# A change to a kernel

A Trainium2 kernel in raw Bass. Each change is traced through the code before it is run; then its result is given, and at the end why.

## The inputs

From the reference program:

~~~python
kernel_name = 'mk_gnn_ffn_d1_gnn_r8_b538a9'
_drawn_inputs = setup_inputs
def setup_inputs(seed: int=0):
    np.random.seed(seed)
    _w = jnp.asarray
    def _rec_inputs():
        import jax
        import jax.numpy as jnp
        _gk = jax.random.key(seed)
        x = -6.415e-05 + 1 * jax.random.normal(jax.random.fold_in(_gk, 1), (2500, 512), jnp.float32)
        src = jax.random.randint(jax.random.fold_in(_gk, 2), (80000,), 0, 2500, jnp.int32)
        dst = jax.random.randint(jax.random.fold_in(_gk, 3), (80000,), 0, 2500, jnp.int32)
        _o = jnp.argsort(dst, stable=True)
        src = src[_o]
        dst = dst[_o]
        return (x, src, dst)
    x, src, dst = _rec_inputs()
    def _L0_gnn_setup():
        import jax, jax.numpy as jnp
        import numpy as np
        N_NODES = 2500
        key = jax.random.key(seed)
        ks = jax.random.split(key, 6)
        d = 512
        E = 80000
        x = jax.random.normal(ks[0], (N_NODES, d), dtype=jnp.float32)
        edge_index = jax.random.randint(ks[1], (2, E), 0, N_NODES, dtype=jnp.int64)
        s = 1.0 / np.sqrt(d)
        W1 = jax.random.uniform(ks[2], (d, d), jnp.float32, -s, s)
        b1 = jax.random.uniform(ks[3], (d,), jnp.float32, -s, s)
        W2 = jax.random.uniform(ks[4], (d, d), jnp.float32, -s, s)
        b2 = jax.random.uniform(ks[5], (d,), jnp.float32, -s, s)
        return {'x': x, 'edge_index': edge_index, 'W1': W1, 'b1': b1, 'W2': W2, 'b2': b2}
    _L0_gnn_all = _L0_gnn_setup()
    _L0_gnn_in = {k: v for k, v in _L0_gnn_all.items() if k in ('W1', 'b1', 'W2', 'b2')}
    del _L0_gnn_all
    def _L0_ffn_setup():
        import jax, jax.numpy as jnp
        import numpy as np
        B, L, D, H, E, K = (8, 1024, 512, 256, 8, 2)
        SCALE = 0.02
        key = jax.random.key(seed)
        ks = jax.random.split(key, 6)
        return {'x': jax.random.normal(ks[0], (B, L, D), dtype=jnp.float32), 'Wg': jax.random.normal(ks[1], (D, E), dtype=jnp.float32) * SCALE, 'W1': jax.random.normal(ks[2], (E, D, H), dtype=jnp.float32) * SCALE, 'b1': jax.random.normal(ks[3], (E, H), dtype=jnp.float32) * SCALE, 'W2': jax.random.normal(ks[4], (E, H, D), dtype=jnp.float32) * SCALE, 'b2': jax.random.normal(ks[5], (E, D), dtype=jnp.float32) * SCALE}
    _L0_ffn_all = _L0_ffn_setup()
    _L0_ffn_in = {k: v for k, v in _L0_ffn_all.items() if k in ('Wg', 'W1', 'b1', 'W2', 'b2')}
    del _L0_ffn_all
    return {'x': x, 'src': src, 'dst': dst, 'L0_gnn_W1': _L0_gnn_in['W1'], 'L0_gnn_b1': _L0_gnn_in['b1'], 'L0_gnn_W2': _L0_gnn_in['W2'], 'L0_gnn_b2': _L0_gnn_in['b2'], 'L0_ffn_Wg': _L0_ffn_in['Wg'], 'L0_ffn_W1': _L0_ffn_in['W1'], 'L0_ffn_b1': _L0_ffn_in['b1'], 'L0_ffn_W2': _L0_ffn_in['W2'], 'L0_ffn_b2': _L0_ffn_in['b2']}
def setup_inputs(seed=0):
    import zlib
    import numpy as np
    out = dict(_drawn_inputs(seed))
    spreads = {}
    factors = {'L0_gnn_b1': 8.0, 'L0_gnn_b2': 3.601, 'L0_ffn_b1': 36.336, 'L0_ffn_b2': 6.562}
    for name, (base, spread) in spreads.items():
        noise = np.random.default_rng([zlib.crc32(name.encode()), seed]).standard_normal(out[name].shape)
        drawn = base * np.exp(spread * noise) if base else spread * noise
        out[name] = jnp.asarray(drawn.astype(out[name].dtype))
    for name, factor in factors.items():
        out[name] = (out[name] * factor).astype(out[name].dtype)
    return out
~~~

## The kernel

This version passes the check below. Parts that the changes do not touch are left out, as marked.

~~~python
from contextlib import ExitStack
import concourse.bass as bass
from concourse import mybir
F32 = mybir.dt.float32
F32R = mybir.dt.float32r
F16 = mybir.dt.float16
BF16 = mybir.dt.bfloat16
I32 = mybir.dt.int32
U32 = mybir.dt.uint32
ALU = mybir.AluOpType
ACT = mybir.ActivationFunctionType
AX = mybir.AxisListType
N, D, E = 2500, 512, 80000
P = 125
T = N // P
KC = D // 128
CH = 128
NCH = E // CH
CPP = NCH // P
W = 20
NW = N // W
MW = W * T
HW = W // 2
MH = MW // 2
KS = 4
SL = 2 * KS
FULL = 255
ROWS = 640
G = 5
GN = N // G
WG = NW // G
PARTS = 5
WP = WG // PARTS
TP = T // PARTS
LOOK = 3
RING = 4
NE, H, HC = 8, 256, 2
B = 256
NB = (2 * N + NE * (B - 1)) // B
MOST = -(-N // B)
SPREAD = 8
NT = 2 * (NB + 1)
CUTS = (slice(0, 112), slice(112, P))
FAR = -1.0e4
EPS = 1e-5
ROUND = 12582912.0
def gnn_moe(nc, x, src, dst, gW1, gb1, gW2, gb2, Wg, eW1, eb1, eW2, eb2, out):
    ctx = ExitStack()
    with ctx:
        def sem(name):
            return ctx.enter_context(nc.semaphore(name))
        def allocator(stack):
            return lambda name, shape, dt: stack.enter_context(nc.sbuf_tensor(name, shape, dt))
        edge_rows = nc.dram_tensor("edge_rows", [ROWS, 2 * CH], F32).ap()
        spans_d = nc.dram_tensor("spans_d", [2, NCH], F32).ap()
        x2_d = nc.dram_tensor("x2_d", [N, D], F32).ap()
        xt_d = nc.dram_tensor("xt_d", [N, D], F32).ap()
        y_d = nc.dram_tensor("y_d", [NB * B, D], F32).ap()
        range_d = nc.dram_tensor("range_d", [1, 2 * NW + 1], I32).ap()
        counts_d = nc.dram_tensor("counts_d", [2, 128, T, N], BF16).ap()
# ... lines 61 to 72 left out
        sb = allocator(graph)
# ... lines 74 to 89 left out
        hot_key = sb("hot_key", [128, RING, SL, MH], F16)
        hot_lo = sb("hot_lo", [128, RING, SL, 128], F16)
# ... lines 92 to 102 left out
        sb = allocator(early)
# ... lines 104 to 130 left out
        sb = allocator(late)
# ... lines 132 to 143 left out
        sb = allocator(ffn)
# ... lines 145 to 149 left out
        for e in range(NE):
            for name, tensors, shape in (("w1_hi", w1_hi, [128, KC, H]), ("w1_lo", w1_lo, [128, KC, H]),
                                         ("w2_hi", w2_hi, [128, HC, D]), ("w2_lo", w2_lo, [128, HC, D])):
                tensors.append(sb(f"{name}_{e}", shape, F32R))
        eb1_col = sb("eb1_col", [128, NE * HC], F32)
        eb2_sb = sb("eb2_sb", [NE, D], F32)
        dest_i = sb("dest_i", [P, 2 * T], I32)
        token_i = sb("token_i", [128, NT], I32)
        expert_i = sb("expert_i", [1, NB], I32)
        end_i = sb("end_i", [1, NE], I32)
# ... lines 160 to 167 left out
        sb = allocator(route)
        before = sb("before", [P, P], F16)
        ones16 = sb("ones16", [P, P], F16)
        topf = sb("topf", [P, 2, T], F32)
        either = sb("either", [P, T, NE], F16)
        goes_on = sb("goes_on", [P, NE, T], F32)
        tile_count = sb("tile_count", [P, NE, T], F32)
        count_up = sb("count_up", [P, NE, T], F32)
        slot_of = sb("slot_of", [P, NE, T], F32)
        blocks = sb("blocks", [P, NE], F32)
        block_end = sb("block_end", [P, NE], F32)
        block_base = sb("block_base", [P, NE], F32)
        picked = sb("picked", [P, 2, T, NE], F32)
        dest = sb("dest", [P, 2 * T], F32)
        dest_tile = sb("dest_tile", [P, 2 * T], F32)
        dest_tile16 = sb("dest_tile16", [P, 2 * T], F16)
        dest_row = sb("dest_row", [P, 2 * T], F16)
        iota_128 = sb("iota_128", [P, 128], F16)
        iota_nt = sb("iota_nt", [P, NT], F16)
        iota_n = sb("iota_n", [P, 2, T], F16)
        iota_p = sb("iota_p", [P, 1], F32)
        iota_k = sb("iota_k", [1, NB], F32)
        at_row = sb("at_row", [P, 2 * T, 128], F16)
        at_tile = sb("at_tile", [P, 2 * T, NT], F16)
        token_part = sb("token_part", [P, 2 * T, 2, NT], F16)
        token_low = sb("token_low", [128, NT], F32)
        ends_before = sb("ends_before", [1, NB, NE], F32)
        expert_f = sb("expert_f", [1, NB], F32)
        route.close()
        work = ExitStack()
        sb = allocator(work)
        xg = sb("xg", [128, 2, 2, D], F32)
        x_now = sb("x_now", [128, 2, D], F32)
        xT_hi, xT_lo = (sb(n, [128, KC, B], F32R) for n in ("xT_hi", "xT_lo"))
        he = sb("he", [128, HC, B], F32)
# ... lines 203 to 206 left out
        sb = allocator(join)
# ... lines 208 to 210 left out
        psum = ctx.enter_context(nc.psum_tensor("psum", [128, 8, 512], F32))
        WIN, AGG, SM = 0, 2, 6
        names = (
# ... lines 214 to 216 left out
            "gen_cleared gen_turned gen_taken gen_free gen_ready gen_win gen_half gen_split gen_stored gen_saved counts_in rest_in "
            "hot_ready win_done counts_ready counts_final agg_main agg_done hT_hi_ready hT_ready mlp1_done relu_ready h1_split "
            "mlp2_done x2_ready std2_ready xt_ready res_in_a res_in_b res_sum x2_out_a x2_out_b xt_turned xt_T_ready gate_done "
            "gate_taken top_ready topi_ready dve_step act_step pool_step "
            "x2_landed route_tables chosen_ready ranked slots_known at_tile_ready parts_ready spread_ready spread_done tokens_ready shifted_ready exp_ready "
            "scores_ready scores_turned scores_T_ready "
            "ew_in_a ew_in_b w_hi_ready w_lo_ready eb_in xg_in_a xg_in_b x_now_ready turned xT_hi_ready xT_ready up_done "
            "gelu_ready he_ready down_done y0_taken y1_taken y_out_a y_out_b yb_in_a yb_in_b yb_in_c yb_in_d "
            "x2_back_in bias_done bias_added summed out_a out_b out_c out_d").split()
        S = {n: sem(n) for n in names}
# ... lines 227 to 236 left out
        def stepper(eng, s):
            count = [0]
            def step(ins):
                ins.then_inc(s, 1)
                count[0] += 1
                eng.wait_ge(s, count[0])
            return step
        def mlp1_chunks(part):
            return {0: (0, 1), 1: (2, 3)}.get(part, ())
        def mlp2_tiles(part):
            return {3: (0, 1), 4: (2, 3)}.get(part, ())
        @block.sync
        def _(sp):
# ... lines 250 to 260 left out
            for t in range(T):
                if t == 4:
# ... lines 263 to 270 left out
                    sp.wait_ge(S["spans_out"], 16)
                    sp.dma_start(spans_b[:], spans_d.rearrange("(o a) c -> o a c", o=1).broadcast_to([NW, 2, NCH])).then_inc(S["spans_in"], 16)
                if t >= 4:
                    sp.wait_ge(S["xn_ready"], t - 3)
# ... lines 275 to 295 left out
            def store(g, tiles):
                for q in tiles:
                    n = 4 * g + q
                    rows = slice(n * P, (n + 1) * P)
                    sp.wait_ge(S["xt_ready"], n + 1)
                    for cut in CUTS:
                        sp.dma_start(x2_d[rows, :][cut], x2[cut, q % 2]).then_inc(x2_out[q % 2], 16)
                        sp.dma_start(xt_d[rows, :][cut], xt[cut, q]).then_inc(x2_out[q % 2], 16)
            def group_counts(n, g):
                return counts[:, g % 2], counts_d[n, :, :, g * GN:(g + 1) * GN]
            def load_expert(e):
                if e >= 2:
                    sp.wait_ge(S["w_hi_ready"], e - 1)
                    sp.wait_ge(S["w_lo_ready"], e - 1)
                sp.dma_start(w_raw[:, e % 2, 0].rearrange("p (k h) -> p k h", k=KC),
                             eW1[e].rearrange("(k p) h -> p k h", p=128)).then_inc(ew_in[e % 2], 16)
                sp.dma_start(w_raw[:, e % 2, 1].rearrange("p (k h) -> p k h", k=HC),
                             eW2[e].rearrange("(k p) h -> p k h", p=128)).then_inc(ew_in[e % 2], 16)
# ... lines 314 to 337 left out
            for e in range(3, NE):
                if e == 4:
                    sp.wait_ge(S["gate_done"], T)
                    sp.dma_start(eb1_col[:], eb1.rearrange("e (k p) -> p (e k)", p=128), allow_slow_non_contiguous=True).then_inc(S["eb_in"], 16)
                    sp.dma_start(eb2_sb[:], eb2[:, :]).then_inc(S["eb_in"], 16)
                load_expert(e)
# ... lines 344 to 361 left out
        def _(pool):
# ... lines 363 to 387 left out
            pool.iota(gen_iota[:], pattern=[[1, MW]], base=0, channel_multiplier=0, **small)
            pool.iota(iota_key[:], pattern=[[1, MH]], base=0, channel_multiplier=0, **small)
            pool.iota(iota_lo[:], pattern=[[1, 128]], base=0, channel_multiplier=0, **small)
            pool.iota(win_base[:], pattern=[[MH, 2], [MW, NW]], base=0, channel_multiplier=0, **small).then_inc(S["tables"], 1)
            def low_parts(a, b):
                for t in range(a, b):
                    pool.wait_ge(S["xn_hi_ready"], t + 1)
                    pool.tensor_tensor(xn_lo[:, t], xn[:, t % 2], xn_hi[:, t], ALU.subtract).then_inc(S["xn_lo_ready"], 1)
            low_parts(0, LOOK)
            pool.wait_ge(S["idx_ready"], 1)
            pool.wait_ge(S["rows_out"], 48)
            for k in range(SL):
                pool.indirect_dma_start(out=slot_rows[:, k], out_offset=None, in_=edge_rows[:, :],
                                        in_offset=bass.IndirectOffsetOnAxis(ap=slot_i[:, k // KS, k % KS:k % KS + 1], axis=0),
                                        bounds_check=ROWS - 1).then_inc(S["gathered"], 16)
            low_parts(LOOK, T)
            for n, (hi, lo, s) in enumerate(((W1_hi, W1_lo, S["w1_in"]), (W2_hi, W2_lo, S["w2_in"]))):
                pool.wait_ge(s, 16)
                step(pool.tensor_copy(hi[:], W_raw[:]))
                pool.tensor_tensor(lo[:], W_raw[:], hi[:].bitcast(F32), ALU.subtract).then_inc(S["w_split"], 1)
            def split_low(e):
                pool.wait_ge(ew_in[e % 2], 32 * (e // 2 + 1))
                pool.wait_ge(S["w_hi_ready"], e + 1)
                pool.tensor_tensor(w1_lo[e][:], w_raw[:, e % 2, 0].rearrange("p (k h) -> p k h", k=KC), w1_hi[e][:].bitcast(F32), ALU.subtract)
                pool.tensor_tensor(w2_lo[e][:], w_raw[:, e % 2, 1].rearrange("p (k h) -> p k h", k=HC), w2_hi[e][:].bitcast(F32), ALU.subtract)\
                    .then_inc(S["w_lo_ready"], 1)
            pool.wait_ge(S["small_in"], 48)
            for g in range(G):
                for m in range(KC):
                    pool.wait_ge(S["relu_ready"], 4 * g + m + 1)
                    if m == 0 and g >= 1:
                        pool.wait_ge(S["mlp2_done"], 4 * g)
                    pool.tensor_tensor(h1_lo[:, m], h1[:, m % 2], h1_hi[:, m].bitcast(F32), ALU.subtract)\
                        .then_inc(S["h1_split"], 1)
                for q in range(4):
                    pool.wait_ge(res_in[q % 2], 32 * (2 * g + q // 2 + 1))
                    pool.tensor_tensor(x_res[:, q % 2], x_res[:, q % 2], b2_row[:], ALU.add).then_inc(S["res_sum"], 1)
                    if g == G - 1 and q == 1:
                        split_low(0)
            for e in range(1, 3):
                split_low(e)
            pool.wait_ge(S["x2_landed"], 1)
            pool.wait_ge(S["gate_done"], T)
            pool.iota(iota_128[:], pattern=[[1, 128]], base=0, channel_multiplier=0, **small)
            pool.iota(iota_nt[:], pattern=[[1, NT]], base=0, channel_multiplier=0, **small)
            pool.iota(iota_n[:], pattern=[[0, 2], [1, T]], base=0, channel_multiplier=0, **small)
            pool.iota(iota_p[:], pattern=[[0, 1]], base=0, channel_multiplier=1, **small)
            pool.iota(iota_k[:], pattern=[[1, NB]], base=0, channel_multiplier=0, **small)
            pool.memset(ones16[:], 1.0)
            pool.memset(before[:], 1.0)
            step(pool.memset(goes_on[:], 1.0))
            pool.affine_select(out=before[:], in_=before[:], compare_op=ALU.is_gt, fill=0.0, base=0,
                               pattern=[[1, P]], channel_multiplier=-1)
            pool.affine_select(out=goes_on[:], in_=goes_on[:], compare_op=ALU.is_gt, fill=0.0, base=0,
                               pattern=[[0, NE], [1, T]], channel_multiplier=0).then_inc(S["route_tables"], 1)
            def gather(k):
                if k >= 2:
                    pool.wait_ge(S["x_now_ready"], k - 1)
                for i in range(2):
                    pool.indirect_dma_start(out=xg[:, k % 2, i], out_offset=None, in_=xt_d[:, :],
                                            in_offset=bass.IndirectOffsetOnAxis(ap=token_i[:, 2 * k + i:2 * k + i + 1], axis=0),
                                            bounds_check=N - 1).then_inc(xg_in[k % 2], 16)
            for e in range(3, NE - 2):
                split_low(e)
            pool.wait_ge(S["tokens_ready"], 1)
            for k in range(NB + 1):
                gather(k)
                if k in (3, 5):
                    split_low(NE - 2 + (k - 3) // 2)
            for b in range(2):
                pool.wait_ge(y_out[b], 16 * ((NB + 1 - b) // 2))
            for n in range(T):
                if n >= 4:
                    pool.wait_ge(S["summed"], n - 3)
                for c in range(2):
                    pool.indirect_dma_start(out=y_back[:, n % 4, c], out_offset=None, in_=y_d[:, :],
                                            in_offset=bass.IndirectOffsetOnAxis(ap=dest_i[:, c * T + n:c * T + n + 1], axis=0),
                                            bounds_check=NB * B - 1).then_inc(yb_in[n % 4], 16)
        @block.scalar
        def _(act):
            step = stepper(act, S["act_step"])
            for n, (raw, s) in enumerate(((gW1, S["w1_in"]), (gW2, S["w2_in"]))):
                if n:
                    act.wait_ge(S["w_split"], 1)
                act.dma_start(W_raw[:], raw.rearrange("(k p) n -> p k n", p=128)).then_inc(s, 16)
                if n == 0:
                    act.dma_start(Wg_sb[:], Wg.rearrange("(k p) e -> p k e", p=128)).then_inc(S["small_in"], 16)
                    act.dma_start(b1_col[:], gb1.rearrange("(k p) -> p k", p=128), allow_slow_non_contiguous=True).then_inc(S["small_in"], 16)
                    act.dma_start(b2_row[:], gb2.rearrange("(o n) -> o n", o=1).broadcast_to([P, D])).then_inc(S["small_in"], 16)
                    act.wait_ge(S["tables"], 2)
                    for t in range(T):
# ... lines 479 to 486 left out
            def load_residual(g, q):
                n = 4 * g + q
                if n >= 2:
                    act.wait_ge(S["x2_ready"], n - 1)
                for cut in CUTS:
                    act.dma_start(x_res[cut, q % 2], x[n * P:(n + 1) * P, :][cut]).then_inc(res_in[q % 2], 16)
            def std2s(g, tiles):
                for q in tiles:
                    act.wait_ge(S["x2_ready"], 4 * g + q + 1)
                    act.activation(ln2[:, q % 2, 8:9], ln2[:, q % 2, 7:8], ACT.Sqrt, bias=eps_t[0:P, 0:1])\
                       .then_inc(S["std2_ready"], 1)
                    if q < 2:
                        load_residual(g, q + 2)
            def gate_rows(g, tiles):
                for q in tiles:
                    n = 4 * g + q
                    act.wait_ge(S["xt_turned"], n + 1)
                    if q == 0 and g + 1 < G:
                        act.wait_ge(S["h1_split"], 4 * (g + 2))
                    if q >= 2:
                        act.wait_ge(S["gate_done"], n - 1)
                    act.activation(h1[:, q % 2], psum[:, SM + q % 2, 0:KC * P], ACT.Copy).then_inc(S["xt_T_ready"], 1)
            def split_high(e):
                act.wait_ge(ew_in[e % 2], 32 * (e // 2 + 1))
                act.activation(w1_hi[e][:], w_raw[:, e % 2, 0].rearrange("p (k h) -> p k h", k=KC), ACT.Copy)
                act.activation(w2_hi[e][:], w_raw[:, e % 2, 1].rearrange("p (k h) -> p k h", k=HC), ACT.Copy).then_inc(S["w_hi_ready"], 1)
            for it in range(G + 3):
                g = it - 2
                for part in range(PARTS):
# ... lines 516 to 523 left out
                    if part == 0 and 0 <= g - 1 < G:
                        std2s(g - 1, (2, 3))
                        if g == G:
                            split_high(2)
                    if g == G - 1 and part in (2, 3):
                        split_high(part - 2)
                    if part == 4 and 0 <= g < G:
                        std2s(g, (0, 1))
                    for j in range(WP):
                        if it < G:
                            w = WG * it + WP * part + j
                            act.wait_ge(S["win_done"], w + 1)
                            if part == 0 and j == 0 and it >= 2:
                                act.wait_ge(S["agg_done"], it - 1)
                            place = W * (WP * part + j)
                            act.activation(counts[:, it % 2, :, place:place + W],
                                           psum[:, WIN + j % 2, 0:MW].rearrange("p (w h) -> p h w", w=W),
                                           ACT.Copy).then_inc(S["counts_ready"], 1)
                        if 0 <= it - 3 and (part, j) == (2, 2):
# ... lines 543 to 553 left out
                                act.wait_ge(S["mlp2_done"], 4 * g)
                            for half in (h1[:, m % 2], h1_hi[:, m]):
                                ins = act.activation(half, psum[:, SM + m % 2, 0:GN], ACT.Relu, bias=b1_col[:, m:m + 1])
                            ins.then_inc(S["relu_ready"], 1)
                        if part == 2:
                            load_residual(g, 0)
                            load_residual(g, 1)
            act.wait_ge(S["x2_landed"], 1)
            split_high(3)
            act.wait_ge(S["shifted_ready"], 1)
            act.activation(shifted[:], shifted[:], ACT.Exp)
            act.activation(share[:], share[:], ACT.Exp).then_inc(S["exp_ready"], 1)
            split_high(4)
            act.wait_ge(S["at_tile_ready"], 1)
            act.activation(token_part[:, :, 0], at_tile[:], ACT.Copy, scale=iota_p[:]).then_inc(S["parts_ready"], 1)
            split_high(5)
            split_high(6)
            def take_block(k):
                act.wait_ge(xg_in[k % 2], 32 * (k // 2 + 1))
                if k >= 1:
                    act.wait_ge(S["turned"], 2 * k)
                act.activation(x_now[:], xg[:, k % 2], ACT.Copy).then_inc(S["x_now_ready"], 1)
            def turned_high(k):
                for i in range(2):
                    act.wait_ge(S["turned"], 2 * k + i + 1)
                    act.activation(xT_hi[:, :, i * 128:(i + 1) * 128], psum[:, i].rearrange("p (c n) -> p c n", c=KC), ACT.Copy)\
                       .then_inc(S["xT_hi_ready"], 1)
            take_block(0)
            turned_high(0)
            take_block(1)
            split_high(7)
            act.wait_ge(S["eb_in"], 32)
            act.wait_ge(S["slots_known"], 1)
            act.sem_inc(S["y1_taken"], 1)
            for k in range(NB):
                expert = act.value_load(expert_i[0:1, k:k + 1], min_val=0, max_val=NE - 1)
                for m in range(HC):
                    act.wait_ge(S["up_done"], HC * k + m + 1)
                    if k >= 1:
                        act.wait_ge(S["he_ready"], HC * (k - 1) + m + 1)
                    act.activation(he[:, m], psum[:, 2 + m, 0:B], ACT.Gelu, bias=eb1_col[:, bass.ds(expert * HC + m, 1)])\
                       .then_inc(S["gelu_ready"], 1)
                turned_high(k + 1)
                if k + 2 <= NB:
                    take_block(k + 2)
                act.wait_ge(S["down_done"], 2 * k + 2)
                if k >= 2:
                    act.wait_ge(y_out[k % 2], 16 * (k // 2))
                act.activation(y[:, k % 2, 1], psum[:, 5], ACT.Copy).then_inc(S["y1_taken"], 1)
        @block.vector
        def _(dve):
            step = stepper(dve, S["dve_step"])
            key_part, lo_part = edge_rows_sb[:, :, 0], edge_rows_sb[:, :, 1]
            dve.wait_ge(S["dst_in"], 32)
            dst_v = dst_i[:].rearrange("p (c e) -> p c e", c=CPP)
            src_v = src_i[:].rearrange("p (c e) -> p c e", c=CPP)
            dve.tensor_reduce(spans[:, 0], dst_v, AX.X, ALU.min)
            dve.tensor_reduce(spans[:, 1], dst_v, AX.X, ALU.max).then_inc(S["spans_ready"], 1)
            dve.wait_ge(S["src_in"], 32)
            step(dve.tensor_scalar(lo_part, src_v, 1.0 / T, 0.5 / T - 0.5, ALU.mult, ALU.add))
            step(dve.tensor_scalar(lo_part, lo_part, ROUND, ROUND, ALU.add, ALU.subtract))
            step(dve.scalar_tensor_tensor(edge_a[:], lo_part, -float(T), src_v, ALU.mult, ALU.add))
            dve.scalar_tensor_tensor(key_part, dst_v, float(T), edge_a[:], ALU.mult, ALU.add).then_inc(S["keys_ready"], 1)
            def normalise(t):
                dve.wait_ge(x_in_sems[t % 4], 32 * (t // 4 + 1))
                step(dve.bn_stats(stat1[:, t], x_in[:, t % 4]))
                dve.bn_aggr(mv1[:, t], stat1[:, t]).then_inc(S["stats_ready"], 1)
            def normalise_end(t):
                dve.wait_ge(S["std_ready"], t + 1)
                step(dve.reciprocal(rstd1[:, t:t + 1], std1[:, t:t + 1]))
                if t >= 2:
                    dve.wait_ge(S["xn_lo_ready"], t - 1)
                ins = dve.tensor_scalar(xn[:, t % 2], x_in[:, t % 4], mv1[:, t, 0:1], rstd1[:, t:t + 1],
                                        ALU.subtract, ALU.mult)
                ins.then_inc(S["xn_ready"], 1)
            def find_windows():
# ... lines 630 to 641 left out
                dve.wait_ge(S["next_in"], 64)
                for n, op in enumerate((ALU.is_gt, ALU.is_equal)):
                    step(dve.tensor_tensor(edge_a[:].rearrange("p c e -> p (c e)"), dst_i[:], dst_next[:, n], op))
                    step(dve.tensor_reduce(flaw[:, n + 2:n + 3], edge_a[:], AX.XY, ALU.max))
                step(dve.tensor_reduce(flaw[:, 4:5], flaw[:, 0:4], AX.X, ALU.add))
                dve.tensor_copy(flaw[:, 0:1], flaw[:, 4:5]).then_inc(S["flaws_ready"], 1)
            def take_rows(k):
                at = 256 * (k % 2)
                keys = psum[:, AGG + k // 2, at:at + NW].rearrange("p (w o) -> p w o", o=1)
                lows = psum[:, AGG + k // 2, at + 128:at + 128 + NW].rearrange("p (w o) -> p w o", o=1)
                base = win_base[:, k // KS].rearrange("p (w o) -> p w o", o=1)
                dve.tensor_tensor(key_w[:, :, k], keys.broadcast_to([128, NW, 2]), base.broadcast_to([128, NW, 2]), ALU.subtract)
                dve.tensor_copy(lo_w[:, :, k], lows.broadcast_to([128, NW, 2])).then_inc(S["rows_used"], 1)
            for t in range(T):
                normalise(t)
# ... lines 657 to 661 left out
            dve.wait_ge(S["tables"], 2)
            dve.wait_ge(S["rows_turned"], SL)
            for k in range(SL):
                take_rows(k)
            dve.wait_ge(S["rows_used"], SL)
            dve.wait_ge(S["flaws_done"], 1)
            dve.tensor_scalar(flag_i[:], psum[0:1, SM, 0:1], 1.0, None, ALU.min).then_inc(S["range_ready"], 2)
# ... lines 669 to 710 left out
            def one_hots(w):
                if w >= RING:
                    dve.wait_ge(S["win_done"], w - RING + 1)
                for hot, iota, value, width in ((hot_key, iota_key, key_w, MH), (hot_lo, iota_lo, lo_w, 128)):
                    shape = [128, SL, width // 2, 2]
                    ins = dve.tensor_tensor(hot[:, w % RING].rearrange("p s (n two) -> p s n two", two=2),
                                            iota[:].rearrange("p (o n two) -> p o n two", o=1, two=2).broadcast_to(shape),
                                            value[:, w].rearrange("p s (o two) -> p s o two", o=1).broadcast_to(shape),
                                            ALU.is_equal)
                ins.then_inc(S["hot_ready"], 1)
            def split_sums(g):
                if g == 0:
                    dve.wait_ge(S["w_split"], 2)
                for c in range(KC):
                    dve.wait_ge(S["hT_hi_ready"], 4 * g + c + 1)
                    dve.tensor_tensor(hT_lo[:, c], psum[:, AGG + c, 0:GN], hT_hi[:, c].bitcast(F32), ALU.subtract)\
                       .then_inc(S["hT_ready"], 1)
            def residual(g, q):
                n = 4 * g + q
                dve.wait_ge(S["mlp2_done"], n + 1)
                dve.wait_ge(S["res_sum"], n + 1)
                if n >= 2:
                    dve.wait_ge(x2_out[q % 2], 64 * (2 * g + q // 2))
                step(dve.tensor_tensor(x2[:, q % 2], psum[0:P, SM + q % 2, :], x_res[:, q % 2], ALU.add))
                step(dve.bn_stats(ln2[:, q % 2, 0:6], x2[:, q % 2]))
                dve.bn_aggr(ln2[:, q % 2, 6:8], ln2[:, q % 2, 0:6]).then_inc(S["x2_ready"], 1)
            def residual_end(g, q):
                n = 4 * g + q
                dve.wait_ge(S["std2_ready"], n + 1)
                if g >= 1:
                    dve.wait_ge(S["xt_turned"], n - 3)
                step(dve.reciprocal(ln2[:, q % 2, 9:10], ln2[:, q % 2, 8:9]))
                dve.tensor_scalar(xt[:, q], x2[:, q % 2], ln2[:, q % 2, 6:7], ln2[:, q % 2, 9:10],
                                  ALU.subtract, ALU.mult).then_inc(S["xt_ready"], 1)
            def gate_take(g, tiles):
                for q in tiles:
# ... lines 747 to 757 left out
            for it in range(G + 3):
                g = it - 2
                for part in range(PARTS):
                    for j in range(WP):
# ... lines 762 to 767 left out
                        if j == RING - 1:
# ... lines 769 to 776 left out
                            elif 0 <= g < G and part == 4:
                                for q in (0, 1):
                                    residual(g, q)
                                for q in (0, 1):
                                    residual_end(g, q)
            def over(ap, shape):
                return ap.broadcast_to(shape)
            dve.wait_ge(S["x2_landed"], 1)
            dve.wait_ge(S["topi_ready"], T)
            step(dve.tensor_copy(topf[:], topi[:, :, 0:2].rearrange("p n c -> p c n")))
            experts = iota_e[:].rearrange("p (o e) -> p o e", o=1).broadcast_to([P, T, NE])
            for c in range(2):
                ins = dve.tensor_tensor(chosen[:, c], experts, topf[:, c].rearrange("p (n o) -> p n o", o=1).broadcast_to([P, T, NE]),
                                        ALU.is_equal)
            step(ins)
            dve.tensor_tensor(either[:], chosen[:, 0], chosen[:, 1], ALU.add).then_inc(S["chosen_ready"], 1)
            dve.tensor_tensor(shifted[:], logits[:], top[:, :, 0:1].broadcast_to([P, T, NE]), ALU.subtract)
            dve.tensor_tensor(share[:], top[:, :, 0:2].rearrange("p n c -> p c n"),
                              top[:, :, 0:1].rearrange("p n o -> p o n").broadcast_to([P, 2, T]), ALU.subtract)\
               .then_inc(S["shifted_ready"], 1)
            dve.wait_ge(S["ranked"], 1)
            step(dve.tensor_copy(tile_count[:], psum[0:P, 1, 0:T * NE].rearrange("p (n e) -> p e n", e=NE)))
            dve.wait_ge(S["route_tables"], 1)
            step(dve.tensor_tensor_scan(count_up[:].rearrange("p e n -> p (e n)"), goes_on[:].rearrange("p e n -> p (e n)"),
                                        tile_count[:].rearrange("p e n -> p (e n)"), 0.0, ALU.mult, ALU.add))
            dve.tensor_tensor(slot_of[:], count_up[:], tile_count[:], ALU.subtract)
            step(dve.tensor_scalar(blocks[:], count_up[:, :, T - 1], 1.0 / B, (B - 1.0) / B - 0.5 + 0.5 / B, ALU.mult, ALU.add))
            step(dve.tensor_scalar(blocks[:], blocks[:], ROUND, ROUND, ALU.add, ALU.subtract))
            step(dve.tensor_scalar(blocks[:], blocks[:], 1.0, None, ALU.max))
            step(dve.tensor_tensor_scan(block_end[:], ones[:].broadcast_to([P, NE]), blocks[:], 0.0, ALU.mult, ALU.add))
            step(dve.tensor_tensor(block_base[:], block_end[:], blocks[:], ALU.subtract))
            step(dve.tensor_tensor(slot_of[:], slot_of[:], psum[0:P, 0, 0:T * NE].rearrange("p (n e) -> p e n", e=NE), ALU.add))
            step(dve.scalar_tensor_tensor(slot_of[:], block_base[:].rearrange("p (e o) -> p e o", o=1).broadcast_to([P, NE, T]),
                                          float(B), slot_of[:], ALU.mult, ALU.add))
            for c in range(2):
                ins = dve.tensor_tensor(picked[:, c], chosen[:, c], slot_of[:].rearrange("p e n -> p n e"), ALU.mult)
            step(ins)
            step(dve.tensor_reduce(dest[:], picked[:].rearrange("p c n e -> p (c n) e"), AX.X, ALU.add))
            step(dve.tensor_scalar(dest_tile[:], dest[:], 1.0 / 128, -0.5 + 0.5 / 128, ALU.mult, ALU.add))
            step(dve.tensor_scalar(dest_tile[:], dest_tile[:], ROUND, ROUND, ALU.add, ALU.subtract))
            dve.tensor_copy(dest_tile16[:], dest_tile[:])
            step(dve.scalar_tensor_tensor(dest_row[:], dest_tile[:], -128.0, dest[:], ALU.mult, ALU.add))
            (dve.tensor_tensor(at_tile[:], iota_nt[:].rearrange("p (o s) -> p o s", o=1).broadcast_to([P, 2 * T, NT]),
                                   dest_tile16[:].rearrange("p (n o) -> p n o", o=1).broadcast_to([P, 2 * T, NT]), ALU.is_equal)
                 .then_inc(S["at_tile_ready"], 1))
            dve.wait_ge(S["at_tile_ready"], 1)
            dve.tensor_tensor(token_part[:, :, 1], at_tile[:],
                              iota_n[:].rearrange("p c (n o) -> p (c n) o", o=1).broadcast_to([P, 2 * T, NT]), ALU.mult)\
               .then_inc(S["parts_ready"], 1)
            for n in range(0, 2 * T, SPREAD):
                dve.tensor_tensor(at_row[:, n:n + SPREAD], iota_128[:].rearrange("p (o s) -> p o s", o=1).broadcast_to([P, SPREAD, 128]),
                                  dest_row[:, n:n + SPREAD].rearrange("p (n o) -> p n o", o=1).broadcast_to([P, SPREAD, 128]),
                                  ALU.is_equal).then_inc(S["spread_ready"], 1)
            step(dve.tensor_tensor(ends_before[:], block_end[0:1].rearrange("p (o e) -> p o e", o=1).broadcast_to([1, NB, NE]),
                                   iota_k[:].rearrange("p (k o) -> p k o", o=1).broadcast_to([1, NB, NE]), ALU.is_le))
            step(dve.tensor_reduce(expert_f[:], ends_before[:], AX.X, ALU.add))
            dve.tensor_scalar(expert_i[:], expert_f[:], float(NE - 1), None, ALU.min)
            dve.tensor_copy(end_i[:], block_end[0:1]).then_inc(S["slots_known"], 1)
            dve.wait_ge(S["spread_done"], 1)
            step(dve.tensor_copy(dest_i[:], dest[:]))
            step(dve.tensor_copy(token_low[:], psum[:, 2, 0:NT]))
            dve.scalar_tensor_tensor(token_i[:], psum[:, 2, NT:2 * NT], float(P), token_low[:], ALU.mult, ALU.add)\
               .then_inc(S["tokens_ready"], 1)
            dve.wait_ge(S["exp_ready"], 1)
            step(dve.tensor_reduce(total[:], shifted[:], AX.X, ALU.add))
            step(dve.reciprocal(total[:], total[:]))
            step(dve.tensor_tensor(share[:], share[:], total[:].rearrange("p (o n) -> p o n", o=1).broadcast_to([P, 2, T]), ALU.mult))
            step(dve.tensor_tensor(share_sum[:], share[:, 0], share[:, 1], ALU.add))
            step(dve.tensor_scalar(share_sum[:], share_sum[:], 1e-6, None, ALU.add))
            step(dve.reciprocal(share_sum[:], share_sum[:]))
            step(dve.tensor_tensor(share[:], share[:], share_sum[:].rearrange("p (o n) -> p o n", o=1).broadcast_to([P, 2, T]), ALU.mult))
            for c in range(2):
                ins = dve.tensor_tensor(chosen[:, c], chosen[:, c], share[:, c].rearrange("p (n o) -> p n o", o=1).broadcast_to([P, T, NE]),
                                        ALU.mult)
            step(ins)
            dve.tensor_tensor(scores[:], chosen[:, 0], chosen[:, 1], ALU.add).then_inc(S["scores_ready"], 1)
# ... lines 853 to 856 left out
            def turned_low(k):
                for i in range(2):
                    dve.wait_ge(S["xT_hi_ready"], 2 * k + i + 1)
                    part = slice(i * 128, (i + 1) * 128)
                    dve.tensor_tensor(xT_lo[:, :, part], psum[:, i].rearrange("p (c n) -> p c n", c=KC),
                                      xT_hi[:, :, part].bitcast(F32), ALU.subtract).then_inc(S["xT_ready"], 1)
# ... lines 863 to 876 left out
            def add_bias(n):
                dve.wait_ge(S["bias_done"], n + 1)
                dve.tensor_tensor(x2_back[:, n], x2_back[:, n], psum[0:P, 1 + n % 4, :], ALU.add).then_inc(S["bias_added"], 1)
# ... lines 880 to 892 left out
        def _(pe):
            mm = pe.matmul
            pe.wait_ge(S["tables"], 2)
            pe.wait_ge(S["gathered"], 16 * SL)
            for k in range(SL):
                at = 256 * (k % 2)
                pe.transpose(psum[:, AGG + k // 2, at:at + NW], slot_rows[:, k, 0:CH], ident[0:NW, 0:NW])
                pe.transpose(psum[:, AGG + k // 2, at + 128:at + 128 + NW], slot_rows[:, k, CH:2 * CH], ident[0:NW, 0:NW])\
                  .then_inc(S["rows_turned"], 1)
            pe.wait_ge(S["flaws_ready"], 1)
            mm(psum[0:1, SM, 0:1], flaw[:, 0:1], ones[:], start=True, stop=True).then_inc(S["flaws_done"], 1)
            pe.wait_ge(S["range_in"], 16)
            flag = pe.value_load(range_row[0:1, 2 * NW:], min_val=0, max_val=1)
            with pe.If(flag > 0):
                pe.wait_ge(S["rows_used"], SL)
                for n, (v, j) in enumerate((v, j) for v in range(2) for j in range(CPP)):
                    ins = pe.transpose(psum[:, AGG + n // 4, 128 * (n % 4):128 * (n % 4) + P], edge_rows_sb[:, j, v], ident[0:P, 0:P])
# ... lines 910 to 912 left out
                pe.reg_mov(visit, 0)
                bank = psum[:, WIN, 0:MW]
                pe.wait_ge(S["bounds_in"], 16)
                with pe.Fori(0, NW) as w:
                    start = pe.value_load(range_row[0:1, bass.ds(w * 2, 1)], min_val=0, max_val=NCH)
                    end = pe.value_load(range_row[0:1, bass.ds(w * 2 + 1, 1)], min_val=1, max_val=NCH + 1)
                    pe.wait_ge(S["gen_stored"], w + 1)
                    mm(bank, self_row[:, bass.ds(w * -1 + 127, 128)], self_cols[:], start=True, stop=False)
                    with pe.Fori(start, end) as c:
                        n = pe.snap(visit, min_val=0, max_val=NW * NCH)
                        pe.wait_ge(S["gen_ready"], n + 1)
                        mm(bank, gen_lo[:], gen_key[:], start=False, stop=False).then_inc(S["gen_free"], 1)
                        pe.reg_add(visit, visit, 1)
                    mm(psum[0:127, WIN, 0:MW], self_row[:, 128:255], self_cols[:], start=False, stop=True)\
                      .then_inc(S["gen_win"], 1)
            def window(w, j):
                free = {0: w, 1: w - 1}.get(j, w - 1)
                if free > 0:
                    pe.wait_ge(S["counts_ready"], free)
                pe.wait_ge(S["hot_ready"], w + 1)
                mm(psum[:, WIN + j % 2, 0:MW], self_row[:, 127 - w:255 - w], self_cols[:], start=True, stop=False)
                for k in range(SL):
                    a = k // KS
                    ins = mm(psum[:, WIN + j % 2, a * MH:(a + 1) * MH], hot_lo[:, w % RING, k], hot_key[:, w % RING, k],
                             start=False, stop=(k == SL - 1))
                ins.then_inc(S["win_done"], 1)
            def sums(g, part):
                if part == 0:
                    pe.wait_ge(S["counts_final"], g + 1)
                    if g >= 1:
                        pe.wait_ge(S["hT_ready"], 4 * g)
                for t in range(TP * part, TP * part + TP):
                    if g == 0:
                        pe.wait_ge(S["xn_hi_ready"], t + 1)
                        pe.wait_ge(S["xn_lo_ready"], t + 1)
                    for n, half in enumerate((xn_hi, xn_lo)):
                        for c in range(KC):
                            ins = mm(psum[:, AGG + c, 0:GN], half[:, t, c * 128:(c + 1) * 128], counts[0:P, g % 2, t],
                                     start=(t == 0 and n == 0), stop=(t == T - 1 and n == 1))
                if part == PARTS - 1:
                    ins.then_inc(S["agg_main"], 1)
                    with pe.If(flag > 0):
                        pe.wait_ge(S["rest_in"], 16 * (g + 1))
                        for t in range(T):
                            for half in (xn_hi, xn_lo):
                                for c in range(KC):
                                    mm(psum[:, AGG + c, 0:GN], half[:, t, c * 128:(c + 1) * 128], counts[0:P, g % 2, t],
                                       start=False, stop=(t == T - 1 and half is xn_lo), skip_group_check=True)
                    mm(psum[0:127, AGG + KC - 1, 0:MW], self_row[:, 128:255], self_cols[:], start=False, stop=True,
                       skip_group_check=True).then_inc(S["agg_done"], 1)
            def mlp1(g, m):
                if m == 0:
# ... lines 965 to 972 left out
                for k in range(KC):
                    for n, (w_, h_) in enumerate(trio):
                        ins = mm(psum[:, SM + m % 2, 0:GN], w_[:, k, cols], h_[:, k], start=(k == 0 and n == 0),
                                 stop=(k == KC - 1 and n == 2))
                ins.then_inc(S["mlp1_done"], 1)
# ... lines 978 to 1005 left out
            def gate(g, tiles):
                for q in tiles:
                    n = 4 * g + q
                    pe.wait_ge(S["xt_T_ready"], n + 1)
                    for c in range(KC):
                        ins = mm(psum[0:P, SM + q % 2, 0:NE], h1[:, q % 2, c * P:(c + 1) * P], Wg_sb[:, c],
                                 start=(c == 0), stop=(c == KC - 1))
                    ins.then_inc(S["gate_done"], 1)
# ... lines 1014 to 1038 left out
            mm(psum[0:P, 0, 0:T * NE], before[:], choices, start=True, stop=True)
            mm(psum[0:P, 1, 0:T * NE], ones16[:], choices, start=True, stop=True).then_inc(S["ranked"], 1)
            pe.wait_ge(S["parts_ready"], 2)
            for n in range(2 * T):
                if n % SPREAD == 0:
                    pe.wait_ge(S["spread_ready"], n // SPREAD + 1)
                ins = mm(psum[:, 2, 0:2 * NT], at_row[:, n], token_part[:, n].rearrange("p a s -> p (a s)"),
                         start=(n == 0), stop=(n == 2 * T - 1))
            ins.then_inc(S["spread_done"], 1)
            def turn(k):
                pe.wait_ge(S["x_now_ready"], k + 1)
                for i in range(2):
                    for c in range(KC):
                        ins = pe.transpose(psum[:, i, c * 128:(c + 1) * 128], x_now[:, i, c * 128:(c + 1) * 128], ident[:])
                    ins.then_inc(S["turned"], 1)
# ... lines 1054 to 1102 left out
            for n in range(T):
                if n >= 4:
                    pe.wait_ge(S["bias_added"], n - 3)
                mm(psum[0:P, 1 + n % 4, :], scores_T[:, n], eb2_sb[:], start=True, stop=True).then_inc(S["bias_done"], 1)
_INS = ["x", "src", "dst", "L0_gnn_W1", "L0_gnn_b1", "L0_gnn_W2", "L0_gnn_b2",
        "L0_ffn_Wg", "L0_ffn_W1", "L0_ffn_b1", "L0_ffn_W2", "L0_ffn_b2"]
def kernel(**inputs):
# ... lines 1110 to 1114 left out
    for name in _INS:
        a = _np.ascontiguousarray(inputs[name])
        arrays[f"in_{name}"] = a
        args.append(nc.dram_tensor(f"in_{name}", a.shape, mybir.dt.from_np(a.dtype), kind="ExternalInput").ap())
    args.append(nc.dram_tensor("out_x", (N, D), F32, kind="ExternalOutput").ap())
# ... lines 1120 to 1123 left out
~~~

## The check

Each version is built for the chip and then run in the instruction-level simulator with its race detector on. The run must end, and the outputs must be finite and agree with the reference within bounds. A version can fail by a data race, a semaphore race, a deadlock, NaN or inf, wrong values, a read of memory that it has not written, or a refusal by the build. The simulator fills memory that was never written with NaN and refuses most reads of bytes that still belong to an earlier tile.

## Change 1, to the kernel above

~~~diff
--- before.py
+++ after.py
@@ -180,11 +180,11 @@
         picked = sb("picked", [P, 2, T, NE], F32)
         dest = sb("dest", [P, 2 * T], F32)
         dest_tile = sb("dest_tile", [P, 2 * T], F32)
-        dest_tile16 = sb("dest_tile16", [P, 2 * T], F16)
-        dest_row = sb("dest_row", [P, 2 * T], F16)
+        dest_tile16 = sb("dest_tile16", [P, 2 * T, 2], F16)
+        dest_row = sb("dest_row", [P, 2 * T, 2], F16)
         iota_128 = sb("iota_128", [P, 128], F16)
         iota_nt = sb("iota_nt", [P, NT], F16)
-        iota_n = sb("iota_n", [P, 2, T], F16)
+        iota_n = sb("iota_n", [P, 2, T, 2], F16)
         iota_p = sb("iota_p", [P, 1], F32)
         iota_k = sb("iota_k", [1, NB], F32)
         at_row = sb("at_row", [P, 2 * T, 128], F16)
@@ -430,7 +430,7 @@
             pool.wait_ge(S["gate_done"], T)
             pool.iota(iota_128[:], pattern=[[1, 128]], base=0, channel_multiplier=0, **small)
             pool.iota(iota_nt[:], pattern=[[1, NT]], base=0, channel_multiplier=0, **small)
-            pool.iota(iota_n[:], pattern=[[0, 2], [1, T]], base=0, channel_multiplier=0, **small)
+            pool.iota(iota_n[:], pattern=[[0, 2], [1, T], [0, 2]], base=0, channel_multiplier=0, **small)
             pool.iota(iota_p[:], pattern=[[0, 1]], base=0, channel_multiplier=1, **small)
             pool.iota(iota_k[:], pattern=[[1, NB]], base=0, channel_multiplier=0, **small)
             pool.memset(ones16[:], 1.0)
@@ -447,13 +447,11 @@
                     pool.indirect_dma_start(out=xg[:, k % 2, i], out_offset=None, in_=xt_d[:, :],
                                             in_offset=bass.IndirectOffsetOnAxis(ap=token_i[:, 2 * k + i:2 * k + i + 1], axis=0),
                                             bounds_check=N - 1).then_inc(xg_in[k % 2], 16)
-            for e in range(3, NE - 2):
-                split_low(e)
             pool.wait_ge(S["tokens_ready"], 1)
             for k in range(NB + 1):
                 gather(k)
-                if k in (3, 5):
-                    split_low(NE - 2 + (k - 3) // 2)
+                if 1 <= k <= NE - 3:
+                    split_low(k + 2)
             for b in range(2):
                 pool.wait_ge(y_out[b], 16 * ((NB + 1 - b) // 2))
             for n in range(T):
@@ -814,19 +812,25 @@
             step(dve.tensor_reduce(dest[:], picked[:].rearrange("p c n e -> p (c n) e"), AX.X, ALU.add))
             step(dve.tensor_scalar(dest_tile[:], dest[:], 1.0 / 128, -0.5 + 0.5 / 128, ALU.mult, ALU.add))
             step(dve.tensor_scalar(dest_tile[:], dest_tile[:], ROUND, ROUND, ALU.add, ALU.subtract))
-            dve.tensor_copy(dest_tile16[:], dest_tile[:])
-            step(dve.scalar_tensor_tensor(dest_row[:], dest_tile[:], -128.0, dest[:], ALU.mult, ALU.add))
-            (dve.tensor_tensor(at_tile[:], iota_nt[:].rearrange("p (o s) -> p o s", o=1).broadcast_to([P, 2 * T, NT]),
-                                   dest_tile16[:].rearrange("p (n o) -> p n o", o=1).broadcast_to([P, 2 * T, NT]), ALU.is_equal)
-                 .then_inc(S["at_tile_ready"], 1))
+            def twice(ap):
+                return ap.rearrange("p (n o) -> p n o", o=1).broadcast_to([P, 2 * T, 2])
+            def pairs(ap):
+                return ap.rearrange("p n (s two) -> p n s two", two=2)
+            def row_pairs(ap, rows):
+                return ap.rearrange("p (o s two) -> p o s two", o=1, two=2).broadcast_to([P, rows, ap.shape[-1] // 2, 2])
+            def pair_over(ap, rows, width):
+                return ap.rearrange("p n (o two) -> p n o two", o=1).broadcast_to([P, rows, width // 2, 2])
+            dve.tensor_copy(dest_tile16[:], twice(dest_tile[:]))
+            step(dve.scalar_tensor_tensor(dest_row[:], twice(dest_tile[:]), -128.0, twice(dest[:]), ALU.mult, ALU.add))
+            dve.tensor_tensor(pairs(at_tile[:]), row_pairs(iota_nt[:], 2 * T), pair_over(dest_tile16[:], 2 * T, NT),
+                              ALU.is_equal).then_inc(S["at_tile_ready"], 1)
             dve.wait_ge(S["at_tile_ready"], 1)
-            dve.tensor_tensor(token_part[:, :, 1], at_tile[:],
-                              iota_n[:].rearrange("p c (n o) -> p (c n) o", o=1).broadcast_to([P, 2 * T, NT]), ALU.mult)\
+            dve.tensor_tensor(pairs(token_part[:, :, 1]), pairs(at_tile[:]),
+                              pair_over(iota_n[:].rearrange("p c n two -> p (c n) two"), 2 * T, NT), ALU.mult)\
                .then_inc(S["parts_ready"], 1)
             for n in range(0, 2 * T, SPREAD):
-                dve.tensor_tensor(at_row[:, n:n + SPREAD], iota_128[:].rearrange("p (o s) -> p o s", o=1).broadcast_to([P, SPREAD, 128]),
-                                  dest_row[:, n:n + SPREAD].rearrange("p (n o) -> p n o", o=1).broadcast_to([P, SPREAD, 128]),
-                                  ALU.is_equal).then_inc(S["spread_ready"], 1)
+                dve.tensor_tensor(pairs(at_row[:, n:n + SPREAD]), row_pairs(iota_128[:], SPREAD),
+                                  pair_over(dest_row[:, n:n + SPREAD], SPREAD, 128), ALU.is_equal).then_inc(S["spread_ready"], 1)
             step(dve.tensor_tensor(ends_before[:], block_end[0:1].rearrange("p (o e) -> p o e", o=1).broadcast_to([1, NB, NE]),
                                    iota_k[:].rearrange("p (k o) -> p k o", o=1).broadcast_to([1, NB, NE]), ALU.is_le))
             step(dve.tensor_reduce(expert_f[:], ends_before[:], AX.X, ALU.add))
@@ -930,12 +934,12 @@
                 if free > 0:
                     pe.wait_ge(S["counts_ready"], free)
                 pe.wait_ge(S["hot_ready"], w + 1)
-                mm(psum[:, WIN + j % 2, 0:MW], self_row[:, 127 - w:255 - w], self_cols[:], start=True, stop=False)
                 for k in range(SL):
                     a = k // KS
-                    ins = mm(psum[:, WIN + j % 2, a * MH:(a + 1) * MH], hot_lo[:, w % RING, k], hot_key[:, w % RING, k],
-                             start=False, stop=(k == SL - 1))
-                ins.then_inc(S["win_done"], 1)
+                    mm(psum[:, WIN + j % 2, a * MH:(a + 1) * MH], hot_lo[:, w % RING, k], hot_key[:, w % RING, k],
+                       start=(k == 0), stop=False)
+                mm(psum[:, WIN + j % 2, 0:MW:T + 1], self_row[:, 127 - w:255 - w], self_cols[:, 0:MW:T + 1],
+                   start=False, stop=True).then_inc(S["win_done"], 1)
             def sums(g, part):
                 if part == 0:
                     pe.wait_ge(S["counts_final"], g + 1)
~~~

### Trace

Step 1. The diff, hunk by hunk.
- Allocation: `dest_tile16`, `dest_row` become [P, 40, 2] F16, and `iota_n` becomes [P, 2, 20, 2] F16.
- Pool tables: the `iota_n` pattern gains `[0, 2]`.
- Pool tail: `for e in range(3, NE - 2): split_low(e)` before `tokens_ready` goes. In the gather loop, `if 1 <= k <= NE - 3: split_low(k + 2)` replaces the calls at k = 3 and 5. Touched: `w_raw`, `w1_lo`, `w2_lo`, `w_lo_ready`, and indirectly `w_hi_ready`, `ew_in`, `x_now_ready`.
- Vector: `at_tile`, `token_part[:, :, 1]` and `at_row` are produced through paired views.
- PE `window`: the self matmul moves from first to last, on columns `0:MW:T + 1`. Start moves to k = 0, and stop and `win_done` move to the self matmul. Banks 0 and 1.

Step 2. Sizes. NB = (5000 + 8·255)//256 = 7040//256 = 27, so NT = 56. Each resized tensor grows by 80 bytes per partition, 240 in total, so no space sum is needed. `iota_n` is written by the pool iota in its whole new shape: [0,2],[1,20],[0,2] gives 80 elements, value n for both copies. `route_tables` is incremented later on the pool, and the vector engine waits on it before the scans that precede the first `iota_n` read.

Step 3. Do the paired views give the same values? `pairs(at_tile[:])` is [P, 40, 28, 2] and `row_pairs(iota_nt[:], 40)` is [P, 40, 28, 2] with s = 0,1 / 2,3 / ... / 54,55. `pair_over(dest_tile16[:], 40, 56)` is [P, 40, 28, 2], reading both stored copies. For `at_row`, each SPREAD slice is [P, 8, 64, 2], for n = 0, 8, 16, 24, 32. The copies come from `twice(dest_tile[:])` and `twice(dest[:])`, both [P, 40, 2]. The `step` on `dest_row` waits for its completion. The copy to `dest_tile16` sits in front of it on the strict FIFO vector queue, and the wait on the later instruction precedes the `at_tile` read, with one intervening op as well. `token_part[:, :, 1]` waits on `at_tile_ready`. Values are integers below 128 in F16, which are exact. This hunk closes.

Step 4. The window accumulation. Does half 1 start clean? For k = 0, a = 0, the columns are 0:200 with `start=True`. The Trainium skill's PSUM page says the first-matmul flag clears the written bits of the whole 2 KiB bank over the quadrants written, and the output spans all 128 partitions. So k = 1, 2, 3 add in 0:200. For k = 4, columns 200:400 have clear bits and are overwritten, and k = 5, 6, 7 add. All 400 columns are written before the last matmul. The columns 0:400:21 are 0, 21, ..., 399, exactly 20, and each was written, so the last matmul adds.

Step 5. Are those the right columns? The key is dst·20 + src mod 20, so a self edge in window w at place i has local key 20i + i = 21i and low part w. That matches stride T + 1 and the shifted `self_row`. The fill of `self_cols` is in left-out lines, so zeros elsewhere are not shown directly. The full-width use of it beforehand had the same intended meaning. Group bookkeeping: before the change, start covered 400 columns and stop only 200:400. Now start covers 0:200 and stop covers the strided set. How such groups are checked is not printed, and the general path also stops on a smaller view (`psum[0:127, WIN, 0:MW]`), which suggests bank-level tracking. This stays a small residual risk.

Step 6. Bank reuse in `window`. For j = 0, w = 5, bank 0 was last used by w = 4 (j = 4), and the wait is `counts_ready` ≥ 5. For w = 6, bank 1 was last used by w = 3, and the wait is ≥ 5. For w = 124, j = 4, the wait is ≥ 123, covering w = 122. `win_done` rides on the last matmul of the window, and matmuls complete in order, so the `hot_key` ring release is also sound.

Step 7. The pool move: who waits on `w_lo_ready`? `load_expert(e)` has `sp.wait_ge(S["w_hi_ready"], e - 1)` and `sp.wait_ge(S["w_lo_ready"], e - 1)`. `split_low(e)` brings `w_lo_ready` to e + 1. Hence load 5 needs `split_low(3)`, load 6 needs `split_low(4)`, and load 7 needs `split_low(5)`.

Step 8. Does the phase before `tokens_ready` still progress? Scalar runs `split_high(3)`, the exponentials, `split_high(4)`, then waits `at_tile_ready` and gives its `parts_ready`, all before `split_high(5)`. Loads 3 and 4 need `w_lo_ready` 2 and 3, supplied by `split_low(0..2)`, which remain in front. PE then has `parts_ready` 2 and gives `spread_done`, and vector gives `tokens_ready`. The pool passes that wait.

Step 9. The gather loop by hand.
- k = 0: `gather(0)`, no wait, no split.
- k = 1: `gather(1)`, no wait. `split_low(3)` needs `w_hi_ready` ≥ 4 and is satisfied. `w_lo_ready` becomes 4. Load 5 goes out, and scalar finishes `split_high(5)`, so `w_hi_ready` is 6.
- k = 2: `gather(2)` first executes `pool.wait_ge(S["x_now_ready"], k - 1)`, that is ≥ 1. `split_low(4)` comes only after it.

Step 10. Who gives `x_now_ready` = 1? Only `take_block(0)` on scalar, printed after `split_high(5)` and `split_high(6)`. `split_high(6)` waits `ew_in[0]` ≥ 32·(3 + 1) = 128, four even loads: experts 0, 2, 4, 6. Load 6 on sync waits `w_lo_ready` ≥ 5, and the value is 4 until `split_low(4)` runs. The chain is: pool at `gather(2)` waits for scalar's `take_block(0)`; scalar at `split_high(6)` waits for load 6; sync at load 6 waits for `split_low(4)`; and that stands behind `gather(2)` on the pool. This is a cycle.

Step 11. Could anything break the cycle? `range(3, NE)` in sync is where experts 3 to 7 are loaded, and the only pool increments of `w_lo_ready` are in `split_low`. Experts 0 to 2 are split before, 3 at k = 1, giving four in all. In the earlier order, `split_low(4)` ran before any gather, so load 6 was released independently of `x_now_ready`. Every wait in the ring is an in-order wait on its engine, so no timing escapes it.

Step 12. Weighing. The paired views and the PSUM reordering hold by the lines printed, with only the builder's group check unseen, if it has one. The four-engine wait ring among pool, scalar and sync (with its load) is certain on every schedule. The forecast is a stop with pool held at `x_now_ready` ≥ 1, scalar at `ew_in[0]` ≥ 128 and sync at `w_lo_ready` ≥ 5. Correcting the count: the ring joins three engines, not four.

Verdict before the run: it deadlocks (chance of passing: 3 in 100).

### Result

The version deadlocked.

~~~text
DeadlockException: Deadlock detected!
simulate(): machine quiescent with 28 timeline(s) still parked — deadlock:
  core 0 I-1745: parked on SemWait { wait: SyncWait { sync_type: semaphore, id: 192, ant_name: Some("ew_in_a"), wait_mode: sem_ge_imm, wait_value: Some(128), wait_reg: None }, receive_overhead_ns: 8 }
  core 0 I-373: parked on SemWait { wait: SyncWait { sync_type: semaphore, id: 195, ant_name: Some("w_lo_ready"), wait_mode: sem_ge_imm, wait_value: Some(5), wait_reg: None }, receive_overhead_ns: 0 }
  core 0 I-3989: parked on SemWait { wait: SyncWait { sync_type: semaphore, id: 201, ant_name: Some("xT_hi_ready"), wait_mode: sem_ge_imm, wait_value: Some(1), wait_reg: None }, receive_overhead_ns: 7 }
  core 0 I-773: parked on SemWait { wait: SyncWait { sync_type: semaphore, id: 199, ant_name: Some("x_now_ready"), wait_mode: sem_ge_imm, wait_value: Some(1), wait_reg: None }, receive_overhead_ns: 8 }
[cut]
~~~

## Trying a fix

Step 10 found this fault. `ew_in_a` 128 is `split_high(6)`, `w_lo_ready` 5 is `load_expert(6)`, and `x_now_ready` 1 is `gather(2)`; `xT_hi_ready` 1 is vector waiting downstream. A repair must put `split_low(4)` before `gather(2)`.

~~~diff
--- before.py
+++ after.py
@@ -451,6 +451,6 @@
             for k in range(NB + 1):
                 gather(k)
-                if 1 <= k <= NE - 3:
-                    split_low(k + 2)
+                if k <= NE - 4:
+                    split_low(k + 3)
             for b in range(2):
                 pool.wait_ge(y_out[b], 16 * ((NB + 1 - b) // 2))
~~~

Splits 3 to 7 now follow gathers 0 to 4. `split_low(4)` precedes `gather(2)`, releasing load 6. `split_low(5)` follows `gather(2)`, whose `x_now_ready` 1 needs no load 7. `split_low(6)` and `split_low(7)` need `w_hi_ready` 7 and 8, both given before scalar's block loop. All five splits still run after `tokens_ready`. The remaining risk is a left-out PE wait, or wrong values or a race that the deadlock hid; both look small. Chance of passing: 88 in 100.

The patched version passed the check.

The run confirms that one gather earlier is enough to break the ring; the patched version was not run on a chip. The patch cures the fault and keeps all five splits after `tokens_ready`, but `gather(2)` now queues behind `split_low(4)`. "A repair must put `split_low(4)` before `gather(2)`" is too strong: moving `take_block(0)` ahead of `split_high(6)` on Scalar would also cut the ring, though no run tested that. `split_low(7)` stands behind `gather(4)`, whose `x_now_ready` 3 comes from `take_block(2)` inside Scalar's block loop. That loop waits for `up_done`, which left-out lines on PE give, so for that part the pass is the only evidence.

## Why change 1 failed

The deciding rule comes from the code: each stream meets its waits in program order, and no printed line gives another increment that would release the ring. Before the change, the low splits of experts 3, 4 and 5 all ran before any gather, so no load waited on Scalar taking a block. A chip would hang too; the Trainium skill's page "Debugging Trainium Hangs" names an unsatisfiable set of semaphore waits as a cause.

The trace in hindsight. The forecast was right, and steps 9 and 10 decided it. Step 12 first says "The four-engine wait ring", but the ring holds three engines, Pool, Scalar and Sync; the same step corrects it. Step 5 rested on the left-out fill of `self_cols` and on a guess about the group check, which is the simulator's. Step 12's "with only the builder's group check unseen" is therefore too strong, because that fill was unseen as well. The patched version keeps the reordered window matmuls and the paired views and passes, so the simulator's check accepts them. The deadlock alone did not test their values.

To carry over. When splits that release weight loads are moved between gathers, follow each load's release count through the consumer that must run before the next gather's wait. Look for a load needed by that consumer whose release stands behind that wait.
